# A change to a kernel

A Trainium2 kernel in raw Bass. Each change is traced through the code before it is run; then its result is given, and at the end why.

## The inputs

From the reference program:

~~~python
kernel_name = 'mk_macaron_d1_jaxref_r4_7f045b'
~~~

The reference program's inputs, by name, type and shape:

~~~text
L0_attn_hidden: float32 [8, 1024, 256]
L0_attn_Wk: float32 [64, 256]
L0_attn_Wv: float32 [64, 256]
L0_attn_Wq: float32 [64, 256]
L0_attn_Wo: float32 [256, 64]
L0_attn_ckw: float32 [64, 4]
L0_attn_ckb: float32 [64]
L0_attn_cvw: float32 [64, 4]
L0_attn_cvb: float32 [64]
L0_attn_cqw: float32 [64, 4]
L0_attn_cqb: float32 [64]
L0_attn_mW1: float32 [64, 64]
L0_attn_mW2: float32 [64, 64]
L0_attn_aW: float32 [64, 256]
L0_attn_ab: float32 [64]
L0_attn_eW: float32 [64, 256]
L0_attn_eb: float32 [64]
L0_attn_tW: float32 [64, 256]
L0_attn_tb: float32 [64]
L0_attn_norm_g: float32 [256]
L0_attn_gW: float32 [256, 256]
L0_attn_gb: float32 [256]
L0_ffn_gate_w: float32 [256, 8]
L0_ffn_w1: float32 [8, 256, 1024]
L0_ffn_w2: float32 [8, 1024, 256]
~~~

## The kernel

This version passes the check below. Parts that the changes do not touch are left out, as marked.

~~~python
from contextlib import ExitStack
import concourse.bass as bass
from concourse import mybir
F32 = mybir.dt.float32
BF16 = mybir.dt.bfloat16
I32 = mybir.dt.int32
ALU = mybir.AluOpType
ACT = mybir.ActivationFunctionType
AX = mybir.AxisListType
P = 128
B, S, H = 8, 1024, 256
D = 64
CH = 128
NCH = S // CH
TOK = B * S
NT = TOK // P
KH = H // P
E, F, CAP = 8, 1024, 320
SLOTS = E * CAP
ST = SLOTS // P
PAIRS = E // 2
PT = ST // PAIRS
KF = F // P
LN_EPS = 1e-5
EPS = 1e-6
BIG = 16384.0
TAPS = 4
BW = B * CH
class Semaphores(dict):
    def __init__(self, nc, ctx, prefix):
        self.nc, self.ctx, self.prefix = nc, ctx, prefix
    def __missing__(self, name):
        self[name] = self.ctx.enter_context(self.nc.semaphore(self.prefix + name))
        return self[name]
def bc(ap, shape):
    return ap.broadcast_to(shape)
def route(nc, sems, ctx, ps, t, name):
    def sem(n):
        return sems[n]
    def sb(n, shape, dt):
        return ctx.enter_context(nc.sbuf_tensor(f"{name}_{n}", shape, dt))
    logits, ones_row = t["logits"], t["ones_row"]
    top = sb("top", [P, NT], F32)
    hit = sb("hit", [P, NT, E], F32)
# ... lines 45 to 66 left out
    QUARTER = NT // 4
# ... lines 68 to 72 left out
    table_ready = sem("table_ready")
    with nc.Block() as block:
        @block.vector
        def _(dve):
            v = nc.vector
            v.tensor_reduce(top[:], logits[:], AX.X, ALU.max).then_inc(chain, 1)
            dve.wait_ge(chain, 1)
            v.tensor_tensor(hit[:], logits[:], bc(top[:].unsqueeze(2), [P, NT, E]), ALU.is_equal).then_inc(chain, 1)
            dve.wait_ge(chain, 2)
            v.tensor_tensor(hit[:], hit[:], bc(t["rank_of_expert"][:].unsqueeze(1), [P, NT, E]),
# ... lines 83 to 151 left out
def experts(nc, sems, ctx, ps, t, name, rows_dram, result_dram):
    def sem(n):
        return sems[n]
    def sb(n, shape, dt=F32):
        return ctx.enter_context(nc.sbuf_tensor(f"{name}_{n}", shape, dt))
# ... lines 157 to 195 left out
    YS = [[(0, 0, P, 0), (1, 0, P, P), (2, 0, D, 2 * P)], [(2, D, D, 0), (3, 0, P, D), (4, 0, P, D + P)]]
    NY = len(YS[0])
    with nc.Block() as block:
        @block.sync
        def _(sp):
            def load_up(g, i):
                sp.dma_start(w1[i][:], t["w1"][bass.ds(g * 2 + i, 1), :, :].rearrange("o (k p) f -> p (o k) f", p=P)
                             ).then_inc(w1_loaded[i], 16)
            def load_down(g, i):
                sp.dma_start(w2[i][:], t["w2"][bass.ds(g * 2 + i, 1), :, :].rearrange("o (k p) h -> p (o k) h", p=P)
                             ).then_inc(w2_loaded[i], 16)
            for i in range(2):
                load_up(0, i)
                load_down(0, i)
            with sp.Fori(1, PAIRS) as g:
                for i in range(2):
                    sp.wait_ge(up_done[i], g * KF)
                    load_up(g, i)
                for i in range(2):
                    sp.wait_ge(y_done[i], g * NY)
                    load_down(g, i)
        @block.gpsimd
        def _(pool):
            def gather(g):
                for j in range(g * PT, (g + 1) * PT):
                    nc.gpsimd.indirect_dma_start(rows[:, j, :], None, rows_dram,
                                                 bass.IndirectOffsetOnAxis(t["gather_index"][:, j:j + 1], 0),
                                                 bounds_check=TOK - 1, oob_is_err=False).then_inc(gathered, 16)
            def power(g):
                pool.wait_ge(var_done, g + 1)
                nc.gpsimd.tensor_tensor(rstd[:], var_eps[:], t["minus_half"][:, 0:PT], ALU.pow).then_inc(rstd_done, 1)
            def scatter(g):
                for i in range(PT):
                    j = g * PT + i
                    pool.wait_ge(y_read, 2 * NY * g + (i + 1 if i < 2 else i + 2))
                    nc.gpsimd.indirect_dma_start(result_dram,
                                                 bass.IndirectOffsetOnAxis(t["scatter_index"][:, j:j + 1], 0),
                                                 rows[:, j, :], None,
                                                 bounds_check=TOK - 1, oob_is_err=False).then_inc(scattered, 16)
# ... lines 235 to 245 left out
        def _(dve):
            v = nc.vector
            def norm(g):
                dve.wait_ge(gathered, 16 * PT * (g + 1))
                for i in range(PT):
                    v.bn_stats(stats[:, i, :], rows[:, bass.ds(g * PT + i, 1), :].rearrange("p o h -> p (o h)")
                               ).then_inc(stats_done, 1)
                dve.wait_ge(stats_done, PT * (g + 1))
                v.memset(spare[:], 0.0)
                for i in range(PT):
                    v.bn_aggr(moments[:, i, :], stats[:, i, :]).then_inc(moments_done, 1)
                dve.wait_ge(moments_done, PT * (g + 1))
                v.tensor_scalar(var_eps[:], moments[:, :, 1], LN_EPS, None, ALU.add).then_inc(var_done, 1)
                dve.wait_ge(rstd_done, g + 1)
                for i in range(PT):
                    v.tensor_scalar(normed[:, i, :], rows[:, bass.ds(g * PT + i, 1), :].rearrange("p o h -> p (o h)"),
                                    moments[:, i, 0:1], rstd[:, i:i + 1], ALU.subtract,
                                    ALU.mult).then_inc(normed_ready, 1)
# ... lines 264 to 278 left out
            def finish(g):
                for i in range(2):
                    for j, (tile, p0, n, _) in enumerate(YS[i]):
                        dve.wait_ge(y_done[i], NY * g + j + 1)
                        r = rows[p0:p0 + n, bass.ds(g * PT + tile, 1), :].rearrange("p o h -> p (o h)")
                        v.scalar_tensor_tensor(r, ps[p0:p0 + n, 6 + (NY * i + j) % 2, 0:H],
                                               prob[p0:p0 + n, tile:tile + 1], r, ALU.mult,
                                               ALU.add).then_inc(y_read, 1)
            norm(0)
            with dve.Fori(0, PAIRS - 1) as g:
                probability(g)
                dve.wait_ge(turned, PT * (g + 1))
                norm(g + 1)
                finish(g)
            probability(PAIRS - 1)
            finish(PAIRS - 1)
        @block.scalar
        def _(act):
# ... lines 297 to 312 left out
            turn(0, True)
            with act.Fori(1, PAIRS) as g:
                turn(g, False)
        @block.tensor
        def _(pe):
            def logits(g, i):
                pe.wait_ge(turned_copied, PT * g + i + 1)
                for k in range(KH):
                    last = nc.tensor.matmul(ps[:, 5, i * E:(i + 1) * E], normedT[:, k, i * P:(i + 1) * P],
                                            t["gate_w"][:, k, :], start=(k == 0), stop=(k == KH - 1))
                return last
            def turn(g, first):
                for i in range(PT):
# ... lines 326 to 334 left out
                    if i:
                        logits(g, i - 1)
                logits(g, PT - 1).then_inc(logits_done, 1)
                for i in range(2):
                    pe.wait_ge(w1_loaded[i], 16 * g + 16)
# ... lines 340 to 358 left out
            turn(0, True)
            with pe.Fori(1, PAIRS) as g:
                turn(g, False)
def first_logits(nc, sems, ctx, ps, t, x_dram, xT_dram, x1_dram):
    def sem(n):
        return sems[n]
    GROUP = 1024
    PER = GROUP // P
    xt = [ctx.enter_context(nc.sbuf_tensor(f"xt{i}", [P, KH, GROUP], F32)) for i in range(2)]
    mean = ctx.enter_context(nc.sbuf_tensor("gate_mean", [P, E], F32))
    stage = ctx.enter_context(nc.sbuf_tensor("stage", [P, 2, P], F32))
# ... lines 370 to 378 left out
    loads = [(t["ident"][:], t["d_ident"]), (t["iota"][:], t["d_iota"]), (t["partition"][:], t["d_partition"]),
             (t["rank_of_expert"][:], t["d_rank"]), (t["gate_w"][:], t["d_gate_w"].rearrange("(k p) e -> p k e", p=P)),
             (stage[:, 0, :], t["d_upper"]), (t["mean_w"][:], t["d_mean_w"]), (stage[:, 1, :], t["d_ones"])]
    with nc.Block() as block:
        @block.sync
        def _(sp):
            def load(n, i):
                sp.dma_start(xt[i][:], xT_dram[:, bass.ds(n * GROUP, GROUP)].rearrange("(k p) n -> p k n", p=P)
                             ).then_inc(loaded[i], 16)
            for dst, src in loads:
                sp.dma_start(dst, src).then_inc(consts, 16)
            load(0, 0)
            load(1, 1)
            with sp.Fori(1, TOK // GROUP // 2) as n:
                for i in range(2):
                    sp.wait_ge(made, n * 2 + i - 1)
                    load(n * 2 + i, i)
        @block.gpsimd
        def _(pool):
            pool.dma_start(x1_dram.rearrange("(a b) h -> a (b h)", a=P), x_dram.rearrange("(a b) h -> a (b h)", a=P)
                           ).then_inc(x_copied, 16)
            pool.wait_ge(x_copied, 16)
        @block.vector
        def _(dve):
# ... lines 403 to 411 left out
            v.tensor_tensor(t["gate_c"][:], t["gate_w"][:], bc(mean[:].unsqueeze(1), [P, KH, E]),
                            ALU.subtract).then_inc(centred, 1)
            with dve.Fori(0, TOK // GROUP // 2) as n:
                for i in range(2):
                    dve.wait_ge(made, n * 2 + i + 1)
                    v.tensor_copy(t["logits"][:, bass.ds(n * (2 * PER) + i * PER, PER), :],
                                  ps[:, i, 0:PER * E].rearrange("p (n e) -> p n e", e=E)).then_inc(read, 1)
        @block.tensor
        def _(pe):
# ... lines 421 to 435 left out
            for i in range(2):
                group(0, i, True)
            with pe.Fori(1, TOK // GROUP // 2) as n:
                for i in range(2):
                    group(n, i, False)
def memory_attention(nc, sems, ctx, ps, t, x_dram, out_dram, d):
    def sem(n):
        return sems[n]
    def sb(n, shape, dt=F32):
        return ctx.enter_context(nc.sbuf_tensor(f"att_{n}", shape, dt))
    def two(n, shape):
        return [sb(f"{n}{i}", shape) for i in range(2)]
    HALF = B // 2
    HW = HALF * CH
# ... lines 450 to 469 left out
    Q = sb("Q", [P, B, CH])
    KV, QAB = two("KV", [P, B, CH]), two("QAB", [P, B, CH])
    P1, M, AB = two("P1", [P, B, CH]), two("M", [P, B, CH]), two("AB", [P, B, CH])
    spare = sb("spare", [P, 1])
    KM, MIX = two("KM", [P, B, 2, D]), two("MIX", [P, B, P])
    GATE, ENDS = two("GATE", [P, B, H]), two("ENDS", [P, B, 2])
    THETA, KNORM = two("THETA", [P, B]), two("KNORM", [P, B])
# ... lines 477 to 493 left out
    var_done, n_clipped, powered = sem("var_done"), sem("n_clipped"), sem("powered")
    x_turned, x_turned_copied = sem("x_turned"), sem("x_turned_copied")
    kv_made, kv_copied, q_made, q_copied = sem("kv_made"), sem("kv_copied"), sem("q_made"), sem("q_copied")
    kv_conv, q_conv, halo_kv, halo_q = sem("kv_conv"), sem("q_conv"), sem("halo_kv"), sem("halo_q")
    ae_made, ae_sig, rates_made, keep_ready, eta_ready = (sem(n) for n in ("ae_made", "ae_sig", "rates_made", "keep_ready", "eta_ready"))
    mom_ready, carry_ready, m_ready, ab_ready, ends_ready = (sem(n) for n in ("mom_ready", "carry_ready", "m_ready", "ab_ready", "ends_ready"))
    qab_ready, mix_ready = sem("qab_ready"), sem("mix_ready")
    gate_made, gate_read = sem("gate_made"), sem("gate_read")
    t_abs, t_exp, t_ln, t_soft, t_sum, theta_ready = (sem(n) for n in ("t_abs", "t_exp", "t_ln", "t_soft", "t_sum", "theta_ready"))
    k_turned, k_squared, km_ready, knorm_ready = (sem(n) for n in ("k_turned", "k_squared", "km_ready", "knorm_ready"))
    qk_made, p1_ready = sem("qk_made"), sem("p1_ready")
    pre_made, sig_ready, hid_ready, tmp_ready, slope_ready = (sem(n) for n in ("pre_made", "sig_ready", "hid_ready", "tmp_ready", "slope_ready"))
    hid_turned, hid_turned_copied, hid_m_ready = sem("hid_turned"), sem("hid_turned_copied"), sem("hid_m_ready")
    res_made, dpre_ready, squared, nsum_ready, small = (sem(n) for n in ("res_made", "dpre_ready", "squared", "nsum_ready", "small"))
    grad_w1_ready, grad_w2_ready = sem("grad_w1_ready"), sem("grad_w2_ready")
    pre2_made, sig2_ready, hid2_ready, hid2_ab_ready = (sem(n) for n in ("pre2_made", "sig2_ready", "hid2_ready", "hid2_ab_ready"))
    hh_made, p2_ready, ret_made, ret_copied = (sem(n) for n in ("hh_made", "p2_ready", "ret_made", "ret_copied"))
    state_made, state_copied, state_turned, w2_copied, gram_made, gram_copied = (
        sem(n) for n in ("state_made", "state_copied", "state_turned", "w2_copied", "gram_made", "gram_copied"))
    o_made, o_squared, o_meaned, o_rs_ready, gated_ready = (sem(n) for n in ("o_made", "o_squared", "o_meaned", "o_rs_ready", "gated_ready"))
    res_loaded, x2_ready, x2_stored, x2_turned, x2_turned_copied = (
        sem(n) for n in ("res_loaded", "x2_ready", "x2_stored", "x2_turned", "x2_turned_copied"))
    lg_made, lg_read = sem("lg_made"), sem("lg_read")
    x_v = x_dram.rearrange("(b c t) h -> c t b h", b=B, t=CH)
    out_v = out_dram.rearrange("(b c t) h -> c t b h", b=B, t=CH)
    def kmajor(a):
        return a.rearrange("(k p) n -> p k n", p=P)
    def step_of(a, c):
        return a[bass.ds(c, 1), :, :, :].rearrange("o t b h -> t (o b) h")
    loads = [(w_kv[:], kmajor(d["w_kv"])), (w_qq[:], kmajor(d["w_qq"])), (w_ae[:], kmajor(d["w_ae"])),
             (w_gt[:], kmajor(d["w_gt"])), (w_o[:], d["w_o"]), (conv_kv[:], d["conv_kv"]), (conv_q[:], d["conv_q"]),
             (b_ae[:], d["b_ae"]), (b_t[:], d["b_t"]), (b_g[:], d["b_g"]), (norm_g[:], d["norm_g"]),
             (mean_a[:], d["mean_a"]), (mean_e[:], d["mean_e"]), (fold[:], d["fold"]), (fold_low[:], d["fold_low"]),
             (state[0][0:D, :, 0:D], d["w1T"]), (state[0][0:D, :, D:2 * D], d["w1T"]),
             (state[0][0:D, :, 2 * D:3 * D], d["w2T"]),
             (read_w[0:D, :, 0:D], d["w2T"]), (read_w[D:P, :, 0:D], d["minus_i"]), (ab_start[:], d["ab_start"])]
    A, BB, C, DD = (ps[:, 2 * i:2 * i + 2, :] for i in range(4))
    def wide(pair):
        return pair.rearrange("p a (b n) -> p (a b) n", n=CH)
    with nc.Block() as block:
        @block.sync
        def _(sp):
            def load_x(c):
                sp.dma_start(x_norm[:], step_of(x_v, c)).then_inc(x_loaded, 16)
            def load_res(c):
                sp.dma_start(x_res[:], step_of(x_v, c)).then_inc(res_loaded, 16)
            def store(c):
                sp.wait_ge(x2_ready, 2 * c + 2)
                sp.dma_start(step_of(out_v, c), x_res[:]).then_inc(x2_stored, 16)
            load_x(0)
            for dst, src in loads:
                sp.dma_start(dst, src).then_inc(consts, 16)
            load_res(0)
            sp.wait_ge(x_turned, 2)
            load_x(1)
            with sp.Fori(0, NCH - 2) as c:
                sp.wait_ge(x_turned, 2 * c + 4)
                load_x(c + 2)
                store(c)
                sp.wait_ge(x2_stored, 16 * c + 16)
                sp.wait_ge(x2_turned, 2 * c + 2)
                load_res(c + 1)
            store(NCH - 2)
            sp.wait_ge(x2_stored, 16 * (NCH - 1))
            sp.wait_ge(x2_turned, 2 * (NCH - 1))
            load_res(NCH - 1)
            store(NCH - 1)
            sp.wait_ge(x2_stored, 16 * NCH)
        @block.gpsimd
        def _(pool):
            g = nc.gpsimd
            def prep(c, par, first):
                pool.wait_ge(ab_ready, c + 1)
                pool.wait_ge(q_conv, TAPS * c + TAPS)
                if not first:
                    pool.wait_ge(state_made, c - 1)
                g.tensor_tensor(QAB[par][:], Q[:], AB[par][:], ALU.mult).then_inc(qab_ready, 1)
                g.tensor_tensor(MIX[par][:, :, 0:D], bc(fold[:].unsqueeze(1), [P, B, D]),
                                bc(AB[par][:, :, CH - 1:CH], [P, B, D]), ALU.mult).then_inc(mix_ready, 1)
                g.tensor_tensor(MIX[par][:, :, D:P], bc(fold_low[:].unsqueeze(1), [P, B, D]),
                                bc(carry[:, :, CH - 1:CH], [P, B, D]), ALU.mult).then_inc(mix_ready, 1)
            def hidden(c, par, first):
                pool.wait_ge(hid_ready, c + 1)
                if not first:
                    pool.wait_ge(state_made, c)
                g.tensor_tensor(hid_m[:], bc(hid[:].unsqueeze(2), [P, B, 2, D]),
                                bc(ENDS[par][:].unsqueeze(3), [P, B, 2, D]), ALU.mult).then_inc(hid_m_ready, 1)
            def norm(c):
                pool.wait_ge(var_done, c + 1)
                g.tensor_tensor(rstd[:], var_eps[:], t["minus_half"][:, 0:B], ALU.pow).then_inc(rstd_done, 1)
            def gradient_norm(c):
                pool.wait_ge(n_clipped, c + 1)
                g.tensor_tensor(n5[:], n4[:], t["minus_half"][:, 0:B], ALU.pow).then_inc(powered, 1)
            def residual(c, par):
                pool.wait_ge(res_loaded, 16 * c + 16)
                for h in range(2):
                    n = slice(h * HALF, (h + 1) * HALF)
                    pool.wait_ge(o_meaned, 2 * c + h + 1)
                    g.tensor_tensor(o_rs[:, n], o_mean[:, n], t["minus_half"][:, n], ALU.pow).then_inc(o_rs_ready, 1)
                    pool.wait_ge(gated_ready, 2 * c + h + 1)
                    g.tensor_tensor(x_res[:, n, :], x_res[:, n, :], GATE[par][:, n, :], ALU.add).then_inc(x2_ready, 1)
            def step(c, par, first, last, norm_too=True):
                pool.wait_ge(ends_ready, c + 1)
                hidden(c, par, first)
                gradient_norm(c)
                if not last:
                    prep(c + 1, 1 - par, first)
                if norm_too:
                    norm(c + 2)
                residual(c, par)
            norm(0)
            prep(0, 0, True)
            norm(1)
            step(0, 0, True, False)
            with pool.Fori(0, NCH // 2 - 2) as i:
                step(i * 2 + 1, 1, False, False)
                step(i * 2 + 2, 0, False, False)
            step(NCH - 3, 1, False, False)
            step(NCH - 2, 0, False, False, norm_too=False)
            step(NCH - 1, 1, False, True, norm_too=False)
        @block.vector
        def _(dve):
            v = nc.vector
            def start():
                dve.wait_ge(consts, 16 * len(loads))
                v.memset(zeros[:], 0.0).then_inc(folded, 1)
                v.memset(spare[:], 0.0).then_inc(lg_read, 1)
                v.memset(raw_kv[:, :, 0:TAPS - 1], 0.0).then_inc(halo_kv, 1)
                v.memset(raw_q[:, :, 0:TAPS - 1], 0.0).then_inc(halo_q, 1)
                v.memset(carry[0:D, :, :], 0.0).then_inc(folded, 1)
                v.memset(state[0][D:P, :, :], 0.0).then_inc(folded, 1)
                v.tensor_tensor(w_gt[:, :, 0:H], w_gt[:, :, 0:H], bc(norm_g[:].unsqueeze(1), [P, KH, H]),
                                ALU.mult).then_inc(folded, 1)
                v.tensor_tensor(b_g[:], b_g[:], norm_g[:], ALU.mult).then_inc(folded, 1)
                dve.wait_ge(folded, 5)
            def moments_of(c):
                dve.wait_ge(x_loaded, 16 * c + 16)
                for b in range(B):
                    v.bn_stats(stats[:, b, :], x_norm[:, b, :]).then_inc(stats_done, 1)
                dve.wait_ge(stats_done, B * c + B)
                v.memset(spare[:], 0.0)
                for b in range(B):
                    v.bn_aggr(moments[:, b, :], stats[:, b, :]).then_inc(moments_done, 1)
                dve.wait_ge(moments_done, B * c + B)
                v.tensor_scalar(var_eps[:], moments[:, :, 1], LN_EPS, None, ALU.add).then_inc(var_done, 1)
            def normalise(c):
                dve.wait_ge(rstd_done, c + 1)
                for b in range(B):
                    v.tensor_scalar(x_norm[:, b, :], x_norm[:, b, :], moments[:, b, 0:1], rstd[:, b:b + 1],
                                    ALU.subtract, ALU.mult).then_inc(x_normed, 1)
            def convolve(c, par, first, very_first=False):
                dve.wait_ge(kv_copied, c + 1)
                dve.wait_ge(q_copied, c + 1)
                if not first:
                    dve.wait_ge(state_made, c - 1)
                    dve.wait_ge(hh_made, c - 1)
                if not very_first:
                    dve.wait_ge(qab_ready, c)
                    dve.wait_ge(qk_made, c)
                lanes = [(KV[par], raw_kv, conv_kv, kv_conv), (Q, raw_q, conv_q, q_conv)]
                for y, x, w, done in lanes:
                    v.tensor_scalar(y[:], x[:, :, TAPS - 1:TAPS - 1 + CH], w[:, TAPS - 1:TAPS], w[:, TAPS:TAPS + 1],
                                    ALU.mult, ALU.add).then_inc(done, 1)
                for n, j in enumerate(range(TAPS - 2, -1, -1)):
                    for y, x, w, done in lanes:
                        dve.wait_ge(done, TAPS * c + n + 1)
                        v.scalar_tensor_tensor(y[:], x[:, :, j:j + CH], w[:, j:j + 1], y[:], ALU.mult,
                                               ALU.add).then_inc(done, 1)
                dve.wait_ge(kv_conv, TAPS * c + TAPS)
                v.tensor_copy(raw_kv[:, :, 0:TAPS - 1], raw_kv[:, :, CH:CH + TAPS - 1]).then_inc(halo_kv, 1)
                dve.wait_ge(q_conv, TAPS * c + TAPS)
                v.tensor_copy(raw_q[:, :, 0:TAPS - 1], raw_q[:, :, CH:CH + TAPS - 1]).then_inc(halo_q, 1)
# ... lines 666 to 675 left out
            def memory_scans(c, par, first):
                dve.wait_ge(keep_ready, c + 1)
                dve.wait_ge(mom_ready, B * c + B)
                for b in range(B):
                    v.tensor_tensor_scan(M[par][:, b, :], keep[:, b, :], mom[:, b, :], 0.0, ALU.mult,
                                         ALU.add).then_inc(m_ready, 1)
                dve.wait_ge(carry_ready, B * c + B)
                for b in range(B):
                    last = v.tensor_tensor_scan(AB[par][:, b, :], keep[:, b, :], carry[:, b, :], ab_start[:, 0:1],
                                                ALU.mult, ALU.add)
                last.then_inc(ab_ready, 1)
                dve.wait_ge(m_ready, B * c + B)
                if not first:
                    dve.wait_ge(hid_m_ready, c - 1)
                v.tensor_copy(ENDS[par][:, :, 0:1], M[par][:, :, CH - 1:CH])
                v.tensor_copy(ENDS[par][:, :, 1:2], mom[:, :, CH - 1:CH]).then_inc(ends_ready, 1)
            def gates(c, par, pairs, first):
                if not first:
                    dve.wait_ge(x2_ready, 2 * c - 2)
                for i in pairs:
                    dve.wait_ge(gate_made, 4 * c + i + 1)
                    src = A if i % 2 else BB
                    v.tensor_tensor(GATE[par][:, 2 * i:2 * i + 2, :], src[:, :, 0:H],
                                    bc(b_g[:].unsqueeze(1), [P, 2, H]), ALU.add)
                    v.tensor_tensor(theta_pre[:, 2 * i:2 * i + 2, :], src[:, :, H:H + D],
                                    bc(b_t[:].unsqueeze(1), [P, 2, D]), ALU.add).then_inc(gate_read, 1)
            def thetas(c, par):
                dve.wait_ge(t_ln, c + 1)
                v.scalar_tensor_tensor(theta_log[:], theta_pre[:], 0.0, theta_log[:], ALU.max,
                                       ALU.add).then_inc(t_soft, 1)
                dve.wait_ge(t_soft, c + 1)
                v.tensor_reduce(theta_sum[:], theta_log[:], AX.X, ALU.add).then_inc(t_sum, 1)
                dve.wait_ge(t_sum, c + 1)
                v.tensor_scalar(THETA[par][:], theta_sum[:], -0.1 * 0.2 / D, None, ALU.mult).then_inc(theta_ready, 1)
            def keys(c, par, first):
                dve.wait_ge(k_turned, c + 1)
                dve.wait_ge(ends_ready, c + 1)
                v.tensor_tensor(KM[par][:], bc(wide(BB)[:, :, 0:D].unsqueeze(2), [P, B, 2, D]),
                                bc(ENDS[par][:].unsqueeze(3), [P, B, 2, D]), ALU.mult).then_inc(km_ready, 1)
                dve.wait_ge(k_squared, c + 1)
                v.tensor_reduce(KNORM[par][:], k_sq[:], AX.X, ALU.add).then_inc(knorm_ready, 1)
                dve.wait_ge(qk_made, c + 1)
                v.tensor_tensor(P1[par][:], wide(A), M[par][:], ALU.mult).then_inc(p1_ready, 1)
            def hidden(c, first):
                dve.wait_ge(sig_ready, c + 1)
                if not first:
                    dve.wait_ge(hid_m_ready, c)
                pre = C[:, 0, :].rearrange("p (b n) -> p b n", n=D)
                v.tensor_tensor(hid[:], pre, sig_h[:], ALU.mult).then_inc(hid_ready, 1)
                dve.wait_ge(hid_ready, c + 1)
                v.scalar_tensor_tensor(slope[:], sig_h[:], 1.0, hid[:], ALU.subtract, ALU.mult).then_inc(tmp_ready, 1)
                dve.wait_ge(tmp_ready, c + 1)
                v.tensor_tensor(slope[:], sig_h[:], slope[:], ALU.subtract).then_inc(slope_ready, 1)
            def gradients(c, par):
                dve.wait_ge(res_made, c + 1)
                dve.wait_ge(slope_ready, c + 1)
                v.tensor_tensor(dpre[:], wide(C)[:, :, D:P], slope[:], ALU.mult).then_inc(dpre_ready, 1)
                dve.wait_ge(squared, 3 * c + 3)
                v.tensor_reduce(nsum[:], squares[:], AX.X, ALU.add).then_inc(nsum_ready, 1)
                dve.wait_ge(nsum_ready, c + 1)
                dve.wait_ge(knorm_ready, c + 1)
                v.tensor_tensor(n1[:], nsum[:, 0, :], nsum[:, 1, :], ALU.mult).then_inc(small, 1)
                v.tensor_tensor(n2[:], nsum[:, 2, :], KNORM[par][:], ALU.mult).then_inc(small, 1)
                dve.wait_ge(small, 4 * c + 2)
                v.tensor_tensor(n3[:], n1[:], n2[:], ALU.add).then_inc(small, 1)
                dve.wait_ge(small, 4 * c + 3)
                v.tensor_scalar(n4[:], n3[:], 0.04, EPS * EPS, ALU.mult, ALU.max).then_inc(n_clipped, 1)
                dve.wait_ge(powered, c + 1)
                dve.wait_ge(theta_ready, c + 1)
                v.scalar_tensor_tensor(factor[:], n5[:], 1.0, THETA[par][:], ALU.min, ALU.mult).then_inc(small, 1)
                dve.wait_ge(small, 4 * c + 4)
                v.tensor_tensor(grad_w1[:], bc(dpre[:].unsqueeze(2), [P, B, 2, D]),
                                bc(factor[:].unsqueeze(2).unsqueeze(3), [P, B, 2, D]),
                                ALU.mult).then_inc(grad_w1_ready, 1)
                v.tensor_tensor(grad_w2[:], wide(C)[:, :, 0:D], bc(factor[:].unsqueeze(2), [P, B, D]),
                                ALU.mult).then_inc(grad_w2_ready, 1)
            def second_hidden(c, par):
                dve.wait_ge(sig2_ready, c + 1)
                v.tensor_tensor(hid2[:], wide(DD), sig_h2[:], ALU.mult).then_inc(hid2_ready, 1)
                dve.wait_ge(hid2_ready, c + 1)
                v.tensor_tensor(hid2_ab[:], hid2[:], AB[par][:], ALU.mult).then_inc(hid2_ab_ready, 1)
            def second_scores(c, par):
                dve.wait_ge(hh_made, c + 1)
                dve.wait_ge(hid2_ab_ready, c + 1)
                v.tensor_tensor(P2[:], wide(DD), M[par][:], ALU.mult).then_inc(p2_ready, 1)
            def gated_output(c, par, h):
                n = slice(h * HALF, (h + 1) * HALF)
                dve.wait_ge(o_squared, B * c + HALF * (h + 1))
                v.tensor_scalar(o_mean[:, n], o_sum[:, n], 1.0 / H, EPS, ALU.mult, ALU.add).then_inc(o_meaned, 1)
                dve.wait_ge(o_rs_ready, 2 * c + h + 1)
                src = (BB if h else DD).rearrange("p a (b n) -> p (a b) n", n=H)
                for b in range(HALF):
                    bb = h * HALF + b
                    last = v.scalar_tensor_tensor(GATE[par][:, bb, :], src[:, b, :], o_rs[:, bb:bb + 1],
                                                  GATE[par][:, bb, :], ALU.mult, ALU.mult)
                last.then_inc(gated_ready, 1)
            def logits(c):
                dve.wait_ge(lg_made, c + 1)
                v.tensor_copy(t["logits"][:].rearrange("p (b c) e -> p b c e", c=NCH)[:, :, bass.ds(c, 1), :],
                              C[:, 0, 0:B * E].rearrange("p (b o e) -> p b o e", o=1, e=E)).then_inc(lg_read, 1)
            def step(c, par, first, last, norm_too=True):
                hidden(c, first)
                gradients(c, par)
                if not last:
                    convolve(c + 1, 1 - par, first)
                second_hidden(c, par)
                if not last:
                    momentum_scans(c + 1, False)
                second_scores(c, par)
                if not last:
                    memory_scans(c + 1, 1 - par, first)
                    gates(c + 1, 1 - par, range(4), first)
                    keys(c + 1, 1 - par, False)
                    thetas(c + 1, 1 - par)
                if norm_too:
                    moments_of(c + 2)
                gated_output(c, par, 0)
                if norm_too:
                    normalise(c + 2)
                gated_output(c, par, 1)
                if not first:
                    logits(c - 1)
            start()
            moments_of(0)
            normalise(0)
            convolve(0, 0, True, True)
            momentum_scans(0, True)
            memory_scans(0, 0, True)
            gates(0, 0, range(4), True)
            keys(0, 0, True)
            thetas(0, 0)
            moments_of(1)
            normalise(1)
            step(0, 0, True, False)
            with dve.Fori(0, NCH // 2 - 2) as i:
                step(i * 2 + 1, 1, False, False)
                step(i * 2 + 2, 0, False, False)
            step(NCH - 3, 1, False, False)
            step(NCH - 2, 0, False, False, norm_too=False)
            step(NCH - 1, 1, False, True, norm_too=False)
            logits(NCH - 1)
        @block.scalar
        def _(act):
            s = nc.scalar
            def turned(c, first):
                if not first:
                    act.wait_ge(gate_made, 4 * c)
                for h, src in enumerate((A, BB)):
                    act.wait_ge(x_turned, 2 * c + h + 1)
                    s.copy(xT[:, :, h * HW:(h + 1) * HW], src).then_inc(x_turned_copied, 1)
            def kv_projection(c):
                act.wait_ge(halo_kv, c + 1)
                act.wait_ge(kv_made, c + 1)
                s.copy(raw_kv[:, :, TAPS - 1:], wide(A)).then_inc(kv_copied, 1)
            def q_projection(c):
                act.wait_ge(halo_q, c + 1)
                act.wait_ge(q_made, c + 1)
                s.copy(raw_q[:, :, TAPS - 1:], wide(BB)).then_inc(q_copied, 1)
            def sigmoids(c, first):
                act.wait_ge(ae_made, c + 1)
                if not first:
                    act.wait_ge(ends_ready, c)
                s.activation(sig_ae, A.rearrange("p a n -> p (a n)"), ACT.Sigmoid,
                             bias=b_ae[:, 0:1]).then_inc(ae_sig, 1)
            def rates(c, first):
                act.wait_ge(rates_made, 2 * c + 1)
                if not first:
                    act.wait_ge(ab_ready, c)
                s.activation(keep[:], wide(BB), ACT.Copy, bias=1.0, scale=-0.1).then_inc(keep_ready, 1)
                act.wait_ge(rates_made, 2 * c + 2)
                s.activation(eta[:], wide(A), ACT.Copy, bias=0.05, scale=0.9).then_inc(eta_ready, 1)
            def thetas(c, first):
                act.wait_ge(gate_read, 4 * c + 4)
                s.activation(theta_log[:], theta_pre[:], ACT.Abs).then_inc(t_abs, 1)
                act.wait_ge(t_abs, c + 1)
                s.activation(theta_log[:], theta_log[:], ACT.Exp, scale=-1.0).then_inc(t_exp, 1)
                act.wait_ge(t_exp, c + 1)
                s.activation(theta_log[:], theta_log[:], ACT.Ln, bias=1.0).then_inc(t_ln, 1)
            def keys(c, first):
                act.wait_ge(km_ready, c + 1)
                if not first:
                    act.wait_ge(knorm_ready, c)
                s.activation(k_sq[:], wide(BB)[:, :, 0:D], ACT.Square).then_inc(k_squared, 1)
            def hidden(c, first):
                act.wait_ge(pre_made, c + 1)
                if not first:
                    act.wait_ge(slope_ready, c)
                s.activation(sig_h[:], C[:, 0, :].rearrange("p (b n) -> p b n", n=D),
                             ACT.Sigmoid).then_inc(sig_ready, 1)
            def hidden_turned(c, par, first):
                act.wait_ge(hid_turned, c + 1)
                s.copy(KV[par][0:D, :, :], wide(C)[0:D, :, :]).then_inc(hid_turned_copied, 1)
                if not first:
                    act.wait_ge(o_squared, B * c)
                s.activation(squares[:, 0, :, :], hid[:], ACT.Square).then_inc(squared, 1)
            def gradients(c):
                act.wait_ge(dpre_ready, c + 1)
                s.activation(squares[:, 1, :, :], wide(C)[:, :, 0:D], ACT.Square).then_inc(squared, 1)
                s.activation(squares[:, 2, :, :], dpre[:], ACT.Square).then_inc(squared, 1)
            def second_hidden(c):
                act.wait_ge(pre2_made, c + 1)
                s.activation(sig_h2[:], wide(DD), ACT.Sigmoid).then_inc(sig2_ready, 1)
            def retrieve(c):
                act.wait_ge(ret_made, c + 1)
                s.copy(retrieved[:], wide(DD)[0:D, :, :]).then_inc(ret_copied, 1)
            def new_state(c, par):
                act.wait_ge(state_made, c + 1)
                new = wide(C)
                s.copy(state[1 - par][:, :, 0:D], new[:, :, 0:D])
                s.copy(state[1 - par][:, :, D:3 * D], new).then_inc(state_copied, 1)
                s.copy(read_w[0:D, :, 0:D], new[0:D, :, D:P]).then_inc(state_copied, 1)
            def new_turned(n):
                act.wait_ge(state_turned, n + 1)
                s.mul(read_w[D:P, :, D:P], wide(C)[D:P, :, 0:D], -1.0).then_inc(w2_copied, 1)
            def new_gram(n):
                act.wait_ge(gram_made, n + 1)
                s.copy(read_w[0:D, :, D:P],
                       C[0:D, 0, :].rearrange("p (b n) -> p b n", n=D)).then_inc(gram_copied, 1)
# ... lines 894 to 904 left out
            def result_turned(c, h):
                act.wait_ge(x2_turned, 2 * c + h + 1)
                s.copy(x2T[:, :, h * HW:(h + 1) * HW], DD).then_inc(x2_turned_copied, 1)
            def step(c, par, first, last):
                hidden(c, first)
                if not last:
                    turned(c + 1, False)
                hidden_turned(c, par, first)
                if not last:
                    kv_projection(c + 1)
                gradients(c)
                if not first:
                    result_turned(c - 1, 0)
                if not last:
                    q_projection(c + 1)
                if not first:
                    result_turned(c - 1, 1)
                if not last:
                    sigmoids(c + 1, False)
                new_state(c, par)
                second_hidden(c)
                new_turned(c + 1)
                if not last:
                    rates(c + 1, False)
                new_gram(c + 1)
                retrieve(c)
                if not last:
                    keys(c + 1, False)
                output_norms(c, first, 0)
                output_norms(c, first, 1)
                if not last:
                    thetas(c + 1, False)
            new_turned(0)
            new_gram(0)
# ... lines 939 to 942 left out
            rates(0, True)
            keys(0, True)
            thetas(0, True)
            step(0, 0, True, False)
            with act.Fori(0, NCH // 2 - 1) as i:
                step(i * 2 + 1, 1, False, False)
                step(i * 2 + 2, 0, False, False)
            step(NCH - 1, 1, False, True)
            result_turned(NCH - 1, 0)
            result_turned(NCH - 1, 1)
        @block.tensor
        def _(pe):
            mm = nc.tensor.matmul
            def turn_x(c, first, out_before=True):
                for h, dst in enumerate((A, BB)):
                    pe.wait_ge(x_normed, B * c + HALF * (h + 1))
                    if not first:
                        pe.wait_ge(p1_ready if h == 0 else knorm_ready, c)
                    if h == 1 and not first and out_before:
                        pe.wait_ge(gated_ready, 2 * c - 2)
                    for b in range(HALF):
                        for k in range(KH):
                            last = nc.tensor.transpose(dst[:, k, b * CH:(b + 1) * CH],
                                                       x_norm[:, h * HALF + b, k * P:(k + 1) * P], t["ident"][:])
                    last.then_inc(x_turned, 1)
            def project(c, dst, w, done):
                for h in range(2):
                    for k in range(KH):
                        last = mm(dst[:, h, :], w[:, k, :], xT[:, k, h * HW:(h + 1) * HW], start=(k == 0),
                                  stop=(k == KH - 1))
                last.then_inc(done, 1)
            def kv_projection(c):
                pe.wait_ge(x_turned_copied, 2 * c + 2)
                project(c, A, w_kv, kv_made)
            def q_projection(c):
                project(c, BB, w_qq, q_made)
            def ae_projection(c):
                pe.wait_ge(kv_copied, c + 1)
                project(c, A, w_ae, ae_made)
            def rates(c):
                pe.wait_ge(ae_sig, c + 1)
                pe.wait_ge(q_copied, c + 1)
                for dst, w in ((BB, mean_a), (A, mean_e)):
                    for h in range(2):
                        last = mm(dst[:, h, :], w[:], sig_ae[:, h * HW:(h + 1) * HW], start=True, stop=True)
                    last.then_inc(rates_made, 1)
            def gates(c, pairs):
                for i in pairs:
                    dst = A if i % 2 else BB
                    if i == 0:
                        pe.wait_ge(keep_ready, c + 1)
                    elif i == 1:
                        pe.wait_ge(eta_ready, c + 1)
                    else:
                        pe.wait_ge(gate_read, 4 * c + i - 1)
                    for j in range(2):
                        b = 2 * i + j
                        for k in range(KH):
                            last = mm(dst[:, j, 0:H + D], xT[:, k, b * CH:(b + 1) * CH], w_gt[:, k, :],
                                      start=(k == 0), stop=(k == KH - 1))
                    last.then_inc(gate_made, 1)
            def keys(c, par):
                pe.wait_ge(kv_conv, TAPS * c + TAPS)
                pe.wait_ge(gate_read, 4 * c + 3)
                for b in range(B):
                    last = nc.tensor.transpose(wide(BB)[:, b, :], KV[par][:, b, :], t["ident"][:])
                last.then_inc(k_turned, 1)
                pe.wait_ge(q_conv, TAPS * c + TAPS)
                pe.wait_ge(gate_read, 4 * c + 4)
                for b in range(B):
                    last = mm(wide(A)[:, b, :], KV[par][0:D, b, :], Q[0:D, b, :], start=True, stop=True)
                last.then_inc(qk_made, 1)
            def hidden(c, par, first):
                pe.wait_ge(kv_conv, TAPS * c + TAPS)
                pe.wait_ge(gram_copied, c + 1)
                if not first:
                    pe.wait_ge(state_copied, 2 * c)
                    pe.wait_ge(lg_read, c)
                for b in range(B):
                    last = mm(C[:, 0, b * D:(b + 1) * D], KV[par][0:D, b, :], state[par][0:D, b, 0:D], start=True, stop=True)
                last.then_inc(pre_made, 1)
            def hidden_turned(c):
                pe.wait_ge(consts, 16 * len(loads))
                pe.wait_ge(hid_ready, c + 1)
                for b in range(B):
                    last = nc.tensor.transpose(wide(C)[0:D, b, :], hid[:, b, :], t["ident"][:])
                last.then_inc(hid_turned, 1)
            def residual(c, par):
                pe.wait_ge(hid_turned_copied, c + 1)
                pe.wait_ge(gram_copied, c + 1)
                for b in range(B):
                    last = mm(wide(C)[:, b, :], KV[par][:, b, :], read_w[:, b, :], start=True, stop=True)
                last.then_inc(res_made, 1)
# ... lines 1036 to 1046 left out
            def second_scores(c, par):
                pe.wait_ge(hid2_ready, c + 1)
                for b in range(B):
                    last = mm(wide(DD)[:, b, :], KV[par][0:D, b, :], hid2[0:D, b, :], start=True, stop=True)
                last.then_inc(hh_made, 1)
            def retrieve(c, par):
                pe.wait_ge(hid2_ab_ready, c + 1)
                pe.wait_ge(p2_ready, c + 1)
                for b in range(B):
                    mm(wide(DD)[0:D, b, :], state[par][:, b, 2 * D:3 * D], hid2_ab[:, b, :], start=True, stop=False)
                    last = mm(wide(DD)[0:D, b, :], grad_w2[:, b, :], P2[:, b, :], start=False, stop=True)
                last.then_inc(ret_made, 1)
# ... lines 1059 to 1071 left out
            def turn_state(st):
                for b in range(B):
                    last = nc.tensor.transpose(wide(C)[:, b, :], st[:, b, D:3 * D], t["ident"][:])
                last.then_inc(state_turned, 1)
            def gram(n):
                pe.wait_ge(consts, 16 * len(loads))
                pe.wait_ge(w2_copied, n + 1)
                for b in range(B):
                    w2 = read_w[D:P, b, D:P]
                    last = mm(C[0:D, 0, b * D:(b + 1) * D], w2, w2, start=True, stop=True)
                last.then_inc(gram_made, 1)
            def outputs(c, h, next_prep):
                if h == 0:
                    pe.wait_ge(ret_copied, c + 1)
                elif next_prep:
                    pe.wait_ge(knorm_ready, c + 2)
                dst = BB if h else DD
                for b in range(HALF):
                    last = mm(dst[:, b // 2, (b % 2) * H:(b % 2 + 1) * H], retrieved[:, h * HALF + b, :], w_o[:],
                              start=True, stop=True)
                last.then_inc(o_made, 1)
            def turn_result(c, h):
                pe.wait_ge(x2_ready, 2 * c + h + 1)
                if h:
                    pe.wait_ge(x2_turned_copied, 2 * c + 1)
                for b in range(HALF):
                    for k in range(KH):
                        last = nc.tensor.transpose(DD[:, k, b * CH:(b + 1) * CH],
                                                   x_res[:, h * HALF + b, k * P:(k + 1) * P], t["ident"][:])
                last.then_inc(x2_turned, 1)
            def logits(c, grams):
                pe.wait_ge(x2_turned_copied, 2 * c + 2)
                pe.wait_ge(gram_copied, grams)
                for b in range(B):
                    for k in range(KH):
                        last = mm(C[:, 0, b * E:(b + 1) * E], x2T[:, k, b * CH:(b + 1) * CH], t["gate_c"][:, k, :],
                                  start=(k == 0), stop=(k == KH - 1))
                last.then_inc(lg_made, 1)
            def step(c, par, first, last):
                hidden(c, par, first)
                if not last:
                    turn_x(c + 1, False, not first)
                hidden_turned(c)
                if not last:
                    kv_projection(c + 1)
                residual(c, par)
                if not first:
                    turn_result(c - 1, 0)
                if not last:
                    q_projection(c + 1)
                if not first:
                    turn_result(c - 1, 1)
                if not last:
                    ae_projection(c + 1)
                new_state(c, par)
                second_hidden(c, par, first)
                pe.wait_ge(state_copied, 2 * c + 2)
                turn_state(state[1 - par])
                if not last:
                    rates(c + 1)
                gram(c + 1)
                second_scores(c, par)
                if not last:
                    gates(c + 1, (0, 1))
                retrieve(c, par)
                if not last:
                    gates(c + 1, (2, 3))
                    keys(c + 1, 1 - par)
                outputs(c, 0, not last)
                outputs(c, 1, not last)
                if not first:
                    logits(c - 1, c + 2)
            pe.wait_ge(consts, 16 * len(loads))
            pe.wait_ge(folded, 5)
            turn_state(state[0])
            gram(0)
            turn_x(0, True)
            kv_projection(0)
            q_projection(0)
            ae_projection(0)
            rates(0)
            gates(0, range(4))
            keys(0, 0)
            step(0, 0, True, False)
            with pe.Fori(0, NCH // 2 - 1) as i:
                step(i * 2 + 1, 1, False, False)
                step(i * 2 + 2, 0, False, False)
            step(NCH - 1, 1, False, True)
            turn_result(NCH - 1, 0)
            turn_result(NCH - 1, 1)
            pe.wait_ge(lg_read, NCH)
            logits(NCH - 1, NCH + 1)
def build(nc, d):
    with ExitStack() as sems, ExitStack() as whole:
        def keep(n, shape, dt=F32):
            return whole.enter_context(nc.sbuf_tensor(n, shape, dt))
        ps = whole.enter_context(nc.psum_tensor("ps", [P, 8, 512], F32))
        t = {
            "ident": keep("ident", [P, P]), "iota": keep("iota", [P, P]), "partition": keep("partition", [P, 1]),
            "rank_of_expert": keep("rank_of_expert", [P, E]), "gate_w": keep("gate_w", [P, KH, E]),
            "gate_c": keep("gate_c", [P, KH, E]), "mean_w": keep("mean_w", [P, P]),
            "upper": keep("upper", [P, P], BF16), "ones_bf": keep("ones_bf", [P, P], BF16),
            "ones_row": keep("ones_row", [P, P]), "minus_half": keep("minus_half", [P, B]), "logits": keep("logits", [P, NT, E]),
            "gather_index": keep("gather_index", [P, ST], I32), "scatter_index": keep("scatter_index", [P, ST], I32),
            "w1": d["w1"], "w2": d["w2"],
        }
        for n in ("ident", "iota", "partition", "rank", "gate_w", "upper", "mean_w", "ones"):
            t["d_" + n] = d[n]
        x1 = nc.dram_tensor("x1", (TOK, H), F32, kind="Internal").ap()
        first = Semaphores(nc, sems, "first_")
        moe = Semaphores(nc, sems, "moe_")
        att = Semaphores(nc, sems, "att_")
        with ExitStack() as ctx:
            first_logits(nc, first, ctx, ps[:], t, d["x"], d["xT"], x1)
        with ExitStack() as ctx:
            route(nc, moe, ctx, ps[:], t, "route1")
        with ExitStack() as ctx:
            experts(nc, moe, ctx, ps[:], t, "moe1", d["x"], x1)
        with ExitStack() as ctx:
            memory_attention(nc, att, ctx, ps[:], t, x1, d["out"], d)
        with nc.Block() as block:
            @block.sync
            def _(sp):
                for n, s in moe.items():
                    if not n.startswith("pool_dma"):
                        sp.sem_clear(s)
        with ExitStack() as ctx:
            route(nc, moe, ctx, ps[:], t, "route2")
        with ExitStack() as ctx:
            experts(nc, moe, ctx, ps[:], t, "moe2", d["out"], d["out"])
def kernel(**inputs):
    import numpy as np
    import concourse.bacc as bacc
    from concourse.bass_utils import run_bass_kernel_spmd
    a = {k.replace("L0_attn_", ""): np.asarray(v) for k, v in inputs.items()}
# ... lines 1207 to 1209 left out
    def over_partitions(row):
        return np.broadcast_to(row[None, :], (P, row.shape[0]))
# ... lines 1212 to 1237 left out
    d = {k: nc.dram_tensor("in_" + k, v.shape, F32, kind="ExternalInput").ap() for k, v in arrays.items()}
    d["out"] = nc.dram_tensor("out_x", (TOK, H), F32, kind="ExternalOutput").ap()
# ... lines 1240 to 1243 left out
~~~

## The check

Each version is built for the chip and then run in the instruction-level simulator with its race detector on. The run must end, and the outputs must be finite and agree with the reference within bounds. A version can fail by a data race, a semaphore race, a deadlock, NaN or inf, wrong values, a read of memory that it has not written, or a refusal by the build. The simulator fills memory that was never written with NaN and refuses most reads of bytes that still belong to an earlier tile.

## Change 1, to the kernel above

~~~diff
--- before.py
+++ after.py
@@ -546,17 +546,20 @@
             load_res(0)
             sp.wait_ge(x_turned, 2)
             load_x(1)
-            with sp.Fori(0, NCH - 2) as c:
-                sp.wait_ge(x_turned, 2 * c + 4)
-                load_x(c + 2)
+            sp.wait_ge(x_turned, 4)
+            load_x(2)
+            with sp.Fori(0, NCH - 3) as c:
                 store(c)
+                sp.wait_ge(x_turned, 2 * c + 6)
+                load_x(c + 3)
                 sp.wait_ge(x2_stored, 16 * c + 16)
                 sp.wait_ge(x2_turned, 2 * c + 2)
                 load_res(c + 1)
-            store(NCH - 2)
-            sp.wait_ge(x2_stored, 16 * (NCH - 1))
-            sp.wait_ge(x2_turned, 2 * (NCH - 1))
-            load_res(NCH - 1)
+            for c in (NCH - 3, NCH - 2):
+                store(c)
+                sp.wait_ge(x2_stored, 16 * (c + 1))
+                sp.wait_ge(x2_turned, 2 * (c + 1))
+                load_res(c + 1)
             store(NCH - 1)
             sp.wait_ge(x2_stored, 16 * NCH)
         @block.gpsimd
@@ -595,11 +598,11 @@
             def step(c, par, first, last, norm_too=True):
                 pool.wait_ge(ends_ready, c + 1)
                 hidden(c, par, first)
-                gradient_norm(c)
-                if not last:
-                    prep(c + 1, 1 - par, first)
                 if norm_too:
                     norm(c + 2)
+                gradient_norm(c)
+                if not last:
+                    prep(c + 1, 1 - par, first)
                 residual(c, par)
             norm(0)
             prep(0, 0, True)
@@ -726,7 +729,7 @@
                 v.scalar_tensor_tensor(slope[:], sig_h[:], 1.0, hid[:], ALU.subtract, ALU.mult).then_inc(tmp_ready, 1)
                 dve.wait_ge(tmp_ready, c + 1)
                 v.tensor_tensor(slope[:], sig_h[:], slope[:], ALU.subtract).then_inc(slope_ready, 1)
-            def gradients(c, par):
+            def gradient_norms(c, par):
                 dve.wait_ge(res_made, c + 1)
                 dve.wait_ge(slope_ready, c + 1)
                 v.tensor_tensor(dpre[:], wide(C)[:, :, D:P], slope[:], ALU.mult).then_inc(dpre_ready, 1)
@@ -740,6 +743,7 @@
                 v.tensor_tensor(n3[:], n1[:], n2[:], ALU.add).then_inc(small, 1)
                 dve.wait_ge(small, 4 * c + 3)
                 v.tensor_scalar(n4[:], n3[:], 0.04, EPS * EPS, ALU.mult, ALU.max).then_inc(n_clipped, 1)
+            def gradients(c, par):
                 dve.wait_ge(powered, c + 1)
                 dve.wait_ge(theta_ready, c + 1)
                 v.scalar_tensor_tensor(factor[:], n5[:], 1.0, THETA[par][:], ALU.min, ALU.mult).then_inc(small, 1)
@@ -775,6 +779,11 @@
                               C[:, 0, 0:B * E].rearrange("p (b o e) -> p b o e", o=1, e=E)).then_inc(lg_read, 1)
             def step(c, par, first, last, norm_too=True):
                 hidden(c, first)
+                if norm_too:
+                    moments_of(c + 2)
+                gradient_norms(c, par)
+                if norm_too:
+                    normalise(c + 2)
                 gradients(c, par)
                 if not last:
                     convolve(c + 1, 1 - par, first)
@@ -785,16 +794,14 @@
                 if not last:
                     memory_scans(c + 1, 1 - par, first)
                     gates(c + 1, 1 - par, range(4), first)
+                if not first:
+                    logits(c - 1)
+                if not last:
                     keys(c + 1, 1 - par, False)
+                gated_output(c, par, 0)
+                gated_output(c, par, 1)
+                if not last:
                     thetas(c + 1, 1 - par)
-                if norm_too:
-                    moments_of(c + 2)
-                gated_output(c, par, 0)
-                if norm_too:
-                    normalise(c + 2)
-                gated_output(c, par, 1)
-                if not first:
-                    logits(c - 1)
             start()
             moments_of(0)
             normalise(0)
@@ -1137,10 +1144,10 @@
                 if not last:
                     gates(c + 1, (2, 3))
                     keys(c + 1, 1 - par)
+                if not first:
+                    logits(c - 1, c + 2)
                 outputs(c, 0, not last)
                 outputs(c, 1, not last)
-                if not first:
-                    logits(c - 1, c + 2)
             pe.wait_ge(consts, 16 * len(loads))
             pe.wait_ge(folded, 5)
             turn_state(state[0])
~~~

### Trace

1. The diff, hunk by hunk.
 - Sync: `load_x(2)` moves ahead of the loop. The loop runs `Fori(0, NCH - 3)`, stores first, then waits `x_turned` 2c+6 and issues `load_x(c + 3)`. The tail becomes a Python loop over 5 and 6. Touches `x_norm`, `x_res`, `x_loaded`, `x2_stored`, `res_loaded`.
 - Pool `step`: `norm(c + 2)` goes before `gradient_norm(c)` and `prep`. Touches `rstd`, `n5`.
 - Vector: `gradients` is split at `n_clipped` into `gradient_norms` and `gradients`.
 - Vector `step`: `moments_of(c + 2)` goes after `hidden`, and `normalise(c + 2)` between the two gradient parts. `logits(c - 1)` goes before `keys`, and both `gated_output` calls before `thetas`.
 - PE `step`: `logits(c - 1, c + 2)` goes before both `outputs`. Touches C bank 4, DD, BB.

2. Sync trip counts, NCH = 8. `load_x` runs for 0, 1 and 2 ahead of the loop. The loop has c = 0..4 and loads 3..7, so all eight chunks load once. `store` covers 0..4 in the loop, 5 and 6 in the tail, then 7. `load_res` runs for 0 ahead, 1..5 in the loop, and 6 and 7 in the tail. Tail waits for c = 5 are `x2_stored` 96 and `x2_turned` 12; for c = 6 they are 112 and 14, the old constants. Each chunk is covered exactly once.

3. Can a load overwrite `x_norm` too early? Chunk 2 waits `x_turned` 4, meaning `turn_x` of 0 and 1. Chunk c+3 waits 2c+6, meaning turns through c+2. At c = 4, chunk 7 waits 14, turns through 6. Each turn had waited `x_normed` for its chunk, so the in-place normalise is done as well. The PE's last transpose carries the increment, and the PE page states that matmuls complete in program order. No early overwrite.

4. Does the earlier `moments_of(c + 2)` close a cycle? At vector step 0, after `hidden(0)`, it needs `x_loaded` 48, hence `x_turned` 4, hence `turn_x(1)` in PE step 0. That turn needs `x_normed` 16 (`normalise(1)` in the prologue), and `p1_ready` and `knorm_ready` 1 (`keys(0)`). `out_before` is False. It precedes everything that needs `gradient_norms(0)`, so it is reached.
 Middle, c = 3: `load_x(5)` comes in sync trip 2, after `store(2)` waits `x2_ready` 6, then `x_turned` 10. The first comes from pool `residual(2)`, fed by `gated_output(2)` in vector step 2. The second is `turn_x(4)` in PE step 3, needing `normalise(4)` from vector step 2, `keys(3)` from step 2, and `gated_ready` 6 from step 2. All precede the vector's wait.
 Last, c = 5: `load_x(7)` needs `x2_ready` 10 and `x_turned` 14, from steps 4 and 5 by the same route. No cycle through this load.

5. Does putting `load_res(c + 1)` behind the later `x_turned` wait starve the pool? At c = 2 it follows `x_turned` 10, that is `turn_x(4)` early in PE step 3. It also needs `x2_turned` 6, from `turn_result(2)` in the same PE step, which needs `x2_ready` 6 and the scalar's `result_turned`. Its consumer is `residual(3)`, at the end of pool step 3. `turn_x(4)` needs nothing of chunk 3's residual, so the wait is satisfiable.

6. Pool and vector handshake. Vector issues `hidden(c)`, `var_done`, `n_clipped`, then waits `rstd_done`, then `powered`. Pool does `hidden(c)`, `norm(c + 2)` waiting `var_done` c+3, then `gradient_norm(c)` waiting `n_clipped` c+1. The orders agree. Pool's `hidden(c)` waits `hid_ready` c+1 and `state_made` c, both earlier. `convolve(c + 1)` waits `qab_ready` c+1, which is `prep(c)` from pool's previous step, so delaying `prep(c + 1)` does not block it.

7. Scratch reuse in the moved norm. `bn_stats` overwrites `stats` after the previous `bn_aggr` was waited on through `moments_done`. `moments` and `rstd` were read by `normalise(c + 1)`. The wait on `x_loaded` for c+2 follows `x_turned`, which follows all eight of those `x_normed` increments. Pool rewrites `rstd` only after `var_done`, later still. `var_eps` is rewritten after `rstd_done` c+2 was waited. These are closed by semaphores rather than issue order.

8. Splitting `gradients`: `small` still receives 4 per step in order (n1, n2, n3, factor), with waits 4c+2, 4c+3, 4c+4. `normalise` between them touches neither `n4` nor `n5`. `theta_ready` c+1 comes from `thetas(c)` at the end of vector step c-1, or the prologue for c = 0. Counts stand.

9. PE logits, C bank 4. It waits `x2_turned_copied` 2c and `gram_copied` c+2. For c = 1: `result_turned(0, 1)` and `new_gram(2)`, both in scalar step 1 ahead of `retrieve`. Neither needs `outputs(1, ·)`. Earlier readers of C: `new_turned(c + 1)` is waited through `w2_copied` before `gram`; `new_state` through `state_copied` 2c+2; `new_gram` by the wait itself. The inner lines of PE `new_state` are left out, unchanged. Afterwards `hidden(c + 1)` waits `lg_read` c+1, which is the initial 1 plus `logits(0..c-1)`. At the end `lg_read` 8 is 1 + 7. Bank 4 is guarded.

10. Could vector `logits(c - 1)` before `keys(c + 1)` deadlock? It needs PE logits, which now follows PE `keys(c + 1)`. That PE part needs `kv_conv`, `q_conv`, and `gate_read` 4(c+1)+4, all from vector work ahead of `logits`. PE `outputs(c, 1)` waits `knorm_ready` c+2 from vector `keys`, but it now stands after PE logits. In the old PE position the vector order would cycle; the PE hunk is what prevents it. For c = 7 no keys exist, and `gram_copied` 9 is reached by `new_gram(8)`.

11. `gated_output` before `thetas`. It waits `o_squared`, from scalar `output_norms`, which follows scalar `keys(c + 1)` needing `km_ready` c+2; vector `keys` is already ahead. Scalar `thetas(c + 1)` comes after `output_norms` and, of other engines' semaphores, waits only `gate_read`. `output_norms`' body is left out; its printed position does not depend on vector `thetas`. Pool `residual(c)` meets `o_meaned`, `o_rs_ready` and `gated_ready` half by half, as the vector calls go. Before it, `prep(c + 1)` needs `ab_ready` c+2, already issued.

12. Banks in the gated reads. h = 0 reads DD (6, 7), while the scalar may read BB (2, 3) for h = 1. The PSUM page makes same-bank access the hazard, and these differ. BB is next written by `turn_x(c + 2)` h = 1 after `gated_ready` 2c+2. DD is next written by `turn_result(c, 0)` after `x2_ready` 2c+1, with its second half after 2c+2. `theta_log` and `theta_pre` are next written after vector `thetas`: `gates` follows it in the vector stream, having consumed `t_soft`, and the scalar waits on the later `gate_read`.

13. Weighing: no cycle, uncovered overwrite or shifted count was found. The riskiest new access is PE logits writing bank 4 earlier, closed by `pe.wait_ge(gram_copied, grams)`. The riskiest wait is vector `logits` ahead of `keys`, closed by the PE hunk that places logits ahead of `outputs`. The residual doubt lies in the unseen body of `output_norms`. The forecast is a pass.

Verdict before the run: it passes the check (chance of passing: 90 in 100).

### Result

The version passed the check.

## Why change 1 passed

A near version deadlocked:

~~~text
DeadlockException: Deadlock detected!
simulate(): machine quiescent with 56 timeline(s) still parked — deadlock:
  core 0 I-1369: parked on SemWait { wait: SyncWait { sync_type: semaphore, id: 150, ant_name: Some("att_var_done"), wait_mode: sem_ge_imm, wait_value: Some(3), wait_reg: None }, receive_overhead_ns: 35 }
  core 0 I-1701: parked on SemWait { wait: SyncWait { sync_type: semaphore, id: 145, ant_name: Some("att_x_loaded"), wait_mode: sem_ge_imm, wait_value: Some(48), wait_reg: None }, receive_overhead_ns: 7 }
[cut]
~~~

From that version to this one:

~~~diff
--- before.py
+++ after.py
@@ -547,15 +547,18 @@
             sp.wait_ge(x_turned, 2)
             load_x(1)
-            with sp.Fori(0, NCH - 2) as c:
+            sp.wait_ge(x_turned, 4)
+            load_x(2)
+            with sp.Fori(0, NCH - 3) as c:
                 store(c)
-                sp.wait_ge(x_turned, 2 * c + 4)
-                load_x(c + 2)
+                sp.wait_ge(x_turned, 2 * c + 6)
+                load_x(c + 3)
                 sp.wait_ge(x2_stored, 16 * c + 16)
                 sp.wait_ge(x2_turned, 2 * c + 2)
                 load_res(c + 1)
-            store(NCH - 2)
-            sp.wait_ge(x2_stored, 16 * (NCH - 1))
-            sp.wait_ge(x2_turned, 2 * (NCH - 1))
-            load_res(NCH - 1)
+            for c in (NCH - 3, NCH - 2):
+                store(c)
+                sp.wait_ge(x2_stored, 16 * (c + 1))
+                sp.wait_ge(x2_turned, 2 * (c + 1))
+                load_res(c + 1)
             store(NCH - 1)
             sp.wait_ge(x2_stored, 16 * NCH)
~~~

The easiest break was the third load of `x_norm`. Vector step 0 now calls `moments_of(c + 2)` before `gradient_norms`, so it waits `x_loaded` 48, while Pool step 0 runs `norm(2)`, waiting `var_done` 3, ahead of `residual(0)`. Load 2 therefore must not depend on chunk 0's result. The lines that ensure this are `sp.wait_ge(x_turned, 4)` and `load_x(2)` before the loop: turn 1 needs only `normalise(1)` and `keys(0)`, both in the prologue.

The near version issued `store(c)` first in trip 0, which waits `x2_ready` 2, and only then `load_x(2)`. `x2_ready` comes from `residual(0)`, behind `norm(2)`, behind `moments_of(2)`, behind load 2: a cycle. The message prints exactly `att_var_done` 3 and `att_x_loaded` 48, which in the printed code only Pool `norm(2)` and Vector `moments_of(2)` wait for; the Sync wait on `x2_ready` 2 is not among the printed lines and is read from the code.

Running one load ahead keeps later trips open. In trip c, `load_x(c + 3)` follows `x2_ready` 2c+2, step c's product, and is first needed in step c+1. The rule comes from the code: a wait must not precede the load that its own producer needs.

The second close place is Vector `logits` before `keys`. It is kept live by PE `logits` standing before `outputs`, whose second half waits `knorm_ready` c+2.

The trace in hindsight. The forecast was right. Step 4 decided it: it follows `x_loaded` 48 to `x_turned` 4 and `turn_x(1)`, then recounts `x2_ready` 6 and `x_turned` 10 for load 5, and 10 and 14 for load 7; all agree with the code. Step 10 rightly closes the other cycle. The trace never says outright that load 2 must avoid `x2_ready` 2, the near version's fault, and step 13 ranks other places as riskiest. Step 9 noted that the inner lines of PE `new_state` are left out and rested on their being unchanged, and steps 11 and 13 left `output_norms` open; the simulator pass settles both for the check, and the chip is not run.

To carry over. When a norm is moved earlier in a software-pipelined step, check that the load feeding it is issued before any wait on that same step's result, the first loop trip above all.
